# A change to a kernel

A Trainium2 kernel in raw Bass. Each change is traced through the code before it is run; then its result is given, and at the end why.

## The inputs

From the reference program:

~~~python
kernel_name = 'mk_flamingo_gated_d1_seqx_r4_38d104'
~~~

The reference program's inputs, by name, type and shape:

~~~text
x: float32 [32, 128, 512]
ctx_2048: float32 [32, 128, 512]
mask_BxS2_bk0: bool [32, 128]
g_xattn: float32 [1]
g_ffn: float32 [1]
L0_ffn_w_gate: float32 [512, 2048]
L0_ffn_w_up: float32 [512, 2048]
L0_ffn_w_down: float32 [2048, 512]
~~~

## The kernel

This version passes the check below. Parts that the changes do not touch are left out, as marked.

~~~python
from contextlib import ExitStack
import concourse.bass as bass
from concourse import mybir
F32 = mybir.dt.float32
F32R = mybir.dt.float32r
BF16 = mybir.dt.bfloat16
U8 = mybir.dt.uint8
ALU = mybir.AluOpType
ACT = mybir.ActivationFunctionType
AX = mybir.AxisListType
P = 128
B, S, D = 32, 128, 512
M = 128
I = 2048
KC = D // P
GROUP = 4
QS = 4
IQ = I // QS
HALF = 512
TILES = HALF // P
PAIRS = B * S // (2 * HALF)
STEPS = PAIRS * QS
UNITS = 2 * STEPS
BUILT = 2 * QS
PROD = 7
# ... lines 26 to 28 left out
RING = 8
# ... lines 30 to 33 left out
X_TO = (0, 1, 5, 3, 4, 2, 6)
X_AT = {m: i for i, m in enumerate(X_TO)}
CONVERT = {1: (0,), 2: (1,), 3: (2, 3)}
# ... lines 37 to 47 stand in the diff
def flamingo_gated(nc, x, ctx, mask, g_xattn, g_ffn, w_gate, w_up, w_down, out):
    xnT_dram = nc.dram_tensor("xnT_scratch", [PAIRS, P, KC, 2 * HALF], F32).ap()
    x1_dram = nc.dram_tensor("x1_scratch", [B, S, D], F32).ap()
    w_dram = nc.dram_tensor("w_scratch", [BUILT, PROD, P, 8 * P], F32).ap()
    xm_dram = nc.dram_tensor("xm_scratch", [PAIRS - 1, PROD, P, 2, 2, HALF], F32).ap()
    dn_dram = nc.dram_tensor("dn_scratch", [QS, P, 2 * GROUP * D], F32).ap()
    gate_view = w_gate.rearrange("(c p) i -> p c i", p=P)
    up_view = w_up.rearrange("(c p) i -> p c i", p=P)
    raw_dram = nc.dram_tensor("down_scratch", [QS, P, GROUP * D], F32).ap()
    down_view = w_down.rearrange("(q p j) n -> q p (j n)", p=P, j=GROUP)
    out_view = out.rearrange("b s d -> s b d")
    x1_view = x1_dram.rearrange("b s d -> s b d")
    whole = ExitStack()
    with whole:
# ... lines 62 to 64 left out
        class Place:
            def __init__(self, at):
                self.at = at
            def __call__(self, name, shape, dtype, size):
# ... lines 69 to 71 left out
                t = nc.alloc_sbuf_tensor_at(name, shape, dtype, offset=base + self.at)
                self.at += (n + 31) // 32 * 32
                assert self.at <= ARENA, (name, self.at)
# ... lines 75 to 78 left out
        xm = sb("xm", [P, PROD, 2, 2, HALF], F32R, 4)
        w_ring = sb("w_ring", [P, PROD, 2, 2, 2, P], F32R, 4)
# ... lines 81 to 83 left out
        rows = sb("rows", [P, RING, D], F32, 4)
        ffn_gate = sb("ffn_gate", [P, 1], F32, 4)
        shared = sb.at
# ... lines 87 to 120 left out
        hidden = sb("hidden", [P, 2, GROUP, HALF], F32, 4)
        beats = sb("beats", [P, 6, HALF], BF16, 2)
        part = sb("part", [P, 2, HALF], BF16, 2)
        at_hi = sb.at
        h_hi = sb("h_hi", [P, 2, GROUP, HALF], F32R, 4)
        h_lo = sb("h_lo", [P, 2, GROUP, HALF], F32R, 4)
        dn = sb("dn", [P, 2, GROUP, D], F32R, 4)
        x_out = sb("x_out", [P, 2, HALF], F32R, 4)
        h_abs = Place(at_hi)("h_abs", [P, 2, GROUP, HALF], F32, 4)
# ... lines 130 to 152 left out
        x1_stored = [sem(f"x1_stored{k}") for k in range(4)]
# ... lines 154 to 157 left out
        w_loaded = [sem(f"w_loaded{k}") for k in range(PROD)]
# ... lines 159 to 161 left out
        down_copied, dn_raw_loaded, dn_stored, dn_loaded = (
            sem(n) for n in ("down_copied", "dn_raw_loaded", "dn_stored", "dn_loaded"))
        dn_hi_done, dn_lo_done = sem("dn_hi_done"), sem("dn_lo_done")
        made = [sem(f"made{k}") for k in range(PROD)]
        a0_copied, a1_copied, d0_copied = ([sem(f"{n}_copied{e}") for e in range(2)] for n in ("a0", "a1", "d0"))
        c11_done, c12_done, c22_done = ([sem(f"{n}_done{e}") for e in range(2)] for n in ("c11", "c12", "c22"))
        silu0_done, silu1_done = ([sem(f"{n}_done{e}") for e in range(2)] for n in ("silu0", "silu1"))
        h0_done, h1_done = ([sem(f"{n}_done{e}") for e in range(2)] for n in ("h0", "h1"))
        abs_done, beats_done, part_done, diff_done, wins_done, kept_done = (
            sem(n) for n in ("abs_done", "beats_done", "part_done", "diff_done", "wins_done", "kept_done"))
        h_hi_done, h_lo_done = sem("h_hi_done"), sem("h_lo_done")
        y_done, y_added, stored = sem("y_done"), sem("y_added"), sem("stored")
        rows_loaded = [sem(f"rows_loaded{h}") for h in range(2)]
        def x1_row(b):
            return rows[:, b] if b < RING else x1[:, b % 4]
        def load_w_piece(sp, u, blk):
            wait(sp, spread_done, 4 * u + blk)
            view = (gate_view, up_view)[blk // 2]
            q = u // 2
            sp.dma_start(w_raw[:], view[:, 2 * (blk % 2):2 * (blk % 2) + 2, q * IQ:(q + 1) * IQ]
                         ).then_inc(w_raw_loaded, 16)
        def load_x_blk(sp, p, k):
            wait(sp, x_lo_done, 7 * (2 * p + k))
# ... lines 185 to 189 left out
        def spread(act, u, blk):
            act.wait_ge(w_raw_loaded, 16 * (4 * u + blk + 1))
            wait(act, w_lo_done, 7 * u)
            g = u % 2
            nc.scalar.activation(w_blk[:, blk], w_raw[:].rearrange("p c (m j) -> p j c m", j=GROUP)[:, 2 * g:2 * g + 2],
                                 ACT.Copy).then_inc(spread_done, 1)
        def w_high(act, u, k):
            if k in (0, 1, 6):
                act.wait_ge(spread_done, 4 * u + (1, 2, 0, 0, 0, 0, 4)[k])
            else:
                act.wait_ge(sums_done, 4 * u + (0, 0, 3, 1, 2, 4)[k])
            if u > 0:
                act.wait_ge(made[k], 2 * u)
                act.wait_ge(w_stored[k], 16 * u)
            nc.scalar.activation(w_ring[:, k, :, 0], w_blk[:, W_FROM[k]], ACT.Copy).then_inc(w_hi_done, 1)
        def w_low(engine, instructions, u, k):
            engine.wait_ge(w_hi_done, 7 * u + k + 1)
            instructions.tensor_tensor(w_ring[:, k, :, 1], w_blk[:, W_FROM[k]], w_ring[:, k, :, 0].bitcast(F32),
                                       ALU.subtract).then_inc(w_lo_done, 1)
        def w_sum(dve, u, i):
            if i == 0:
                dve.wait_ge(spread_done, 4 * u + 4)
                nc.vector.tensor_tensor(w_blk[:, 4], w_blk[:, 2], w_blk[:, 3], ALU.add).then_inc(sums_done, 1)
            if i == 1:
                dve.wait_ge(sums_done, 4 * u + 1)
                nc.vector.tensor_tensor(w_blk[:, 2], w_blk[:, 0], w_blk[:, 2], ALU.subtract).then_inc(sums_done, 1)
            if i == 2:
                dve.wait_ge(w_lo_done, 7 * u + 1)
                dve.wait_ge(sums_done, 4 * u + 2)
                nc.vector.tensor_tensor(w_blk[:, 0], w_blk[:, 4], w_blk[:, 0], ALU.subtract).then_inc(sums_done, 1)
            if i == 3:
                dve.wait_ge(w_lo_done, 7 * u + 2)
                dve.wait_ge(sums_done, 4 * u + 3)
                nc.vector.tensor_tensor(w_blk[:, 1], w_blk[:, 1], w_blk[:, 0], ALU.subtract).then_inc(sums_done, 1)
# ... lines 224 to 227 left out
        def x_high(act, p, k, i):
# ... lines 229 to 233 left out
            if p > 0:
                wait(act, x_out_stored, 16 * (7 * (n - 2) + i))
            nc.scalar.activation(x_to(p, k, i)[0], x_blk[:, X_FROM[i]], ACT.Copy).then_inc(x_hi_done, 1)
        def x_low(engine, instructions, p, k, i):
            high, low = x_to(p, k, i)
            engine.wait_ge(x_hi_done, 7 * (2 * p + k) + i + 1)
            instructions.tensor_tensor(low, x_blk[:, X_FROM[i]], high.bitcast(F32), ALU.subtract).then_inc(x_lo_done, 1)
        def x_sum(dve, p, k, i):
            n = 2 * p + k
            if i == 3:
                dve.wait_ge(x_lo_done, 7 * n + 1)
                nc.vector.tensor_tensor(x_blk[:, 0], x_blk[:, 1], x_blk[:, 0], ALU.subtract).then_inc(x_sum_done, 1)
            if i == 4:
                dve.wait_ge(x_sum_done, 4 * n + 1)
                nc.vector.tensor_tensor(x_blk[:, 1], x_blk[:, 3], x_blk[:, 1], ALU.subtract).then_inc(x_sum_done, 1)
            if i == 5:
                dve.wait_ge(x_lo_done, 7 * n + 3)
                dve.wait_ge(x_sum_done, 4 * n + 2)
                nc.vector.tensor_tensor(x_blk[:, 3], x_blk[:, 3], x_blk[:, 0], ALU.subtract).then_inc(x_sum_done, 1)
            if i == 6:
# ... lines 254 to 260 stand in the diff
        block = whole.enter_context(nc.Block())
        @block.sync
        def _(sp):
            def load(b):
                wait(sp, av_done, b - RING + 1)
                wait(sp, x1_done, b - RING + 1)
# ... lines 267 to 274 left out
            def x_stored_at(s, point):
                if (at := x_point(s, point)) is not None:
                    store_x(*at)
            def store_w(u, k):
                sp.wait_ge(w_lo_done, 7 * u + k + 1)
                sp.dma_start(w_dram[u, k], w_ring[:, k].rearrange("p e h c m -> p (e h c m)").bitcast(F32)
# ... lines 281 to 289 stand in the diff
                if s < QS:
                    if s == 0:
                        sp.wait_ge(down_copied, 16)
                    else:
# ... lines 294 to 302 stand in the diff
                sp.dma_start(dn_dram[q], dn[:].rearrange("p h j n -> p (h j n)").bitcast(F32)).then_inc(dn_stored, 16)
            def load_xm(p, k):
                sp.wait_ge(made[k], 4 * QS * p)
                if k == 0:
                    sp.wait_ge(x_out_stored, 16 * 14 * p)
                sp.dma_start(xm[:, k].rearrange("p h c n -> p (h c n)").bitcast(F32),
                             xm_dram[p - 1, k].rearrange("p h c n -> p (h c n)")).then_inc(xm_loaded[k], 16)
            def rows_out(p, order):
                h = ORDER[order]
# ... lines 312 to 324 stand in the diff
                    sp.dma_start(mask_in, mask.rearrange("b m -> (b m)").rearrange("(a n) -> a n", a=1)
                                 .to_broadcast([P, B * M])).then_inc(mask_loaded, 16)
                    for n, g in enumerate((g_xattn, g_ffn)):
                        sp.dma_start(gates_in[:, n:n + 1], g.rearrange("(a n) -> a n", a=1)
                                     .to_broadcast([P, 1])).then_inc(gates_loaded, 16)
            load_w_piece(sp, 0, 0)
            for n in range(SLOTS):
                if 0 <= n - 5 < B:
                    if n + 3 < B:
                        load(n + 3)
                    if n - 5 >= RING:
                        sp.wait_ge(x1_done, n - 4)
                        sp.dma_start(x1_dram[n - 5], x1[:, (n - 5) % 4]).then_inc(x1_stored[(n - 5) % 4], 16)
                b = n - LAG
                if b >= 0 and b % TILES == TILES - 1:
                    h = b // TILES
# ... lines 341 to 405 stand in the diff
                    b = B - RING + TILES * h + t
                    sp.dma_start(out_view[:, b], rows[:, TILES * h + t]).then_inc(stored, 16)
            sp.wait_ge(stored, 16 * (2 * (PAIRS - 1) + RING))
        @block.gpsimd
        def _(pool):
# ... lines 411 to 429 left out
            for n in range(SLOTS):
# ... lines 431 to 450 left out
                if n in CONVERT:
                    pool.wait_ge(mask_loaded, 16)
                    for at_m in CONVERT[n]:
# ... lines 454 to 464 stand in the diff
                b = n - 1
                if 0 <= b < B:
                    wait(act, scores_done, b - 1)
# ... lines 468 to 472 left out
                if 0 <= b < B:
                    act.wait_ge(neg_max_done, b + 1)
                    wait(act, pT_done, b - 1)
# ... lines 476 to 478 left out
                if b < B:
                    wait(act, xT_done, b - 1)
# ... lines 481 to 485 left out
                if 0 <= b < B:
                    h = b // TILES
# ... lines 488 to 490 left out
                    if b % TILES == 0:
                        wait(act, xnT_stored[h % 2], 16 * (h // 2))
                    act.wait_ge(nT_done, b + 1)
                    nc.scalar.activation(x1nT[:, h % 2, :, (b % TILES) * P:(b % TILES) * P + P], ps_nT,
                                         ACT.Copy).then_inc(nT_copied, 1)
                b = n - 3
                if 0 <= b < B:
                    act.wait_ge(pT_done, b + 1)
                    wait(act, av_done, b - 1)
                    nc.scalar.activation(probsT[:, b % 2], ps_pT[:, 0:P], ACT.Copy).then_inc(pT_copied, 1)
                if n == 1:
# ... lines 502 to 513 stand in the diff
                act.wait_ge(made[0], 2 * u + e + 1)
                wait(act, h0_done[e], u)
                nc.scalar.activation(cp[:, e, 0], ps_a[e][:], ACT.Copy).then_inc(a0_copied[e], 1)
            def copy_a1(u, e):
                act.wait_ge(made[2], 2 * u + e + 1)
# ... lines 519 to 527 stand in the diff
                nc.scalar.activation(cp[:, e, 0], cp[:, e, 0], ACT.Silu).then_inc(silu0_done[e], 1)
            def silu1(u, e):
                act.wait_ge(c12_done[e], u + 1)
                nc.scalar.activation(cp[:, e, 1], cp[:, e, 1], ACT.Silu).then_inc(silu1_done[e], 1)
# ... lines 532 to 542 stand in the diff
                nc.scalar.activation(dn[:, 0, j], dn[:, 1, j].bitcast(F32), ACT.Copy).then_inc(dn_hi_done, 1)
            def x_high_at(s, point):
                if (at := x_point(s, point)) is not None:
                    x_high(act, *at)
# ... lines 547 to 549 left out
            for k in range(4):
                act.wait_ge(x1_stored[k], 16 * (B - RING) // 4)
# ... lines 552 to 559 stand in the diff
                if s > 0:
# ... lines 561 to 639 stand in the diff
            for n in range(SLOTS):
                if n < B:
# ... lines 642 to 657 left out
                if 0 <= b < B:
                    wait(dve, probs_done, b - 1)
# ... lines 660 to 668 left out
                if 0 <= b < B:
                    dve.wait_ge(out_scale_done, b + 1)
                    dve.wait_ge(av_done, b + 1)
                    if b >= RING + 4:
                        dve.wait_ge(x1_stored[b % 4], 16 * ((b - RING) // 4))
# ... lines 674 to 676 left out
                if 0 <= b < B:
                    wait(dve, nT_done, b - 1)
                    dve.wait_ge(rstd_done[1], b + 1)
                    nc.vector.tensor_scalar(x1n[:, b % 2], x1_row(b), bn_mv[:, 1, b % RING, 0:1],
                                            rstd[:, 1, b % RING:b % RING + 1], ALU.subtract, ALU.mult).then_inc(x1n_done, 1)
# ... lines 682 to 688 left out
                    nc.vector.tensor_scalar(gate_valid[:], valid[:], xattn_gate[:], None, ALU.mult).then_inc(gate_valid_done, 1)
                if n - 1 in W0_AT:
# ... lines 691 to 702 stand in the diff
                dve.wait_ge(made[1], 2 * u + e + 1)
# ... lines 704 to 710 stand in the diff
            def add_c12(u, e):
                dve.wait_ge(made[5], 2 * u + e + 1)
# ... lines 713 to 725 stand in the diff
            def compare(s, order, pairs):
# ... lines 727 to 741 stand in the diff
                nc.vector.tensor_tensor(beats[:, 2:4], beats[:, 2:4], beats[:, 0:2], ALU.subtract).then_inc(diff_done, 1)
                nc.vector.tensor_tensor(part[:], part[:], beats[:, PAIR[0, 3]:PAIR[0, 3] + 1].to_broadcast([P, 2, HALF]),
                                        ALU.add)
                dve.wait_ge(diff_done, hs + 1)
# ... lines 746 to 756 stand in the diff
                                                   ALU.mult).then_inc(kept_done, 1)
# ... lines 758 to 764 stand in the diff
                n = TILES * (2 * s + order) + t
                h = ORDER[order]
                dve.wait_ge(y_done, n + 1)
                if s >= QS and s % QS == 0 and t == 0:
                    dve.wait_ge(rows_loaded[h], 16 * (s // QS))
                row = rows[:, TILES * h + t]
# ... lines 771 to 874 stand in the diff
            for t in range(TILES):
                add_y(s, 1, t)
        @block.tensor
        def _(pe):
            pe.wait_ge(ident_done, 1)
            for n in range(SLOTS):
                b = n - 1
                if 0 <= b < B:
                    pe.wait_ge(ctx_in_loaded[b % RING], 16 * (b // RING + 1))
                    wait(pe, cT_copied, b)
                    for c in range(KC):
                        last = nc.tensor.transpose(ps_cT[:, c], ctx_in[:, b % RING, c * P:(c + 1) * P], ident[:])
                    last.then_inc(cT_done, 1)
                    pe.wait_ge(xn_done, b + 1)
                    wait(pe, xT_copied, b)
                    for c in range(KC):
                        last = nc.tensor.transpose(ps_xT[:, c], xn[:, b % 2, c * P:(c + 1) * P], ident[:])
                    last.then_inc(xT_done, 1)
                b = n - 2
                if 0 <= b < B:
                    pe.wait_ge(xT_copied, b + 1)
                    pe.wait_ge(cT_copied, b + 1)
                    wait(pe, neg_scores_done, b - 1)
                    for c in range(KC):
                        last = nc.tensor.matmul(ps_sc[b % 2][:, 0:M], xnT[:, b % 2, c], ctxT[:, b % 2, c],
                                                start=(c == 0), stop=(c == KC - 1))
                    last.then_inc(scores_done, 1)
                b = n - 7
                if 0 <= b < B:
                    pe.wait_ge(x1n_done, b + 1)
                    wait(pe, nT_copied, b)
                    for c in range(KC):
                        last = nc.tensor.transpose(ps_nT[:, c], x1n[:, b % 2, c * P:(c + 1) * P], ident[:])
                    last.then_inc(nT_done, 1)
                b = n - 4
                if 0 <= b < B:
                    pe.wait_ge(pT_copied, b + 1)
                    wait(pe, x1_done, b - 1)
# ... lines 913 to 915 left out
                if 0 <= b < B:
                    pe.wait_ge(probs_done, b + 1)
                    wait(pe, pT_copied, b)
                    nc.tensor.transpose(ps_pT[:, 0:P], probs[:, b % 2], ident[:]).then_inc(pT_done, 1)
            bank = (ps_a, ps_c, ps_a, ps_d, ps_a, ps_d, ps_a)
            def product(u, k, e):
                p = u // (2 * QS)
# ... lines 923 to 930 stand in the diff
                        pe.wait_ge(xm_loaded[k], 16 * p)
                if k == 0:
                    wait(pe, h0_done[e], u)
                    if u == 0:
                        pe.wait_ge((xT_copied, cT_copied)[e], B)
                if k == 1:
                    wait(pe, c11_done[e], u)
# ... lines 938 to 941 left out
                if k == 3:
                    wait(pe, c12_done[e], u)
# ... lines 944 to 951 left out
                to = bank[k][e][:]
                begins = k in (0, 1, 3)
                for c in range(2):
                    nc.tensor.matmul(to, w_ring[:, k, e, 0, c], xm[:, k, 0, c], start=begins and c == 0, stop=False,
                                     skip_group_check=not begins)
                    nc.tensor.matmul(to, w_ring[:, k, e, 0, c], xm[:, k, 1, c], start=False, stop=False,
                                     skip_group_check=not begins)
                    last = nc.tensor.matmul(to, w_ring[:, k, e, 1, c], xm[:, k, 0, c], start=False, stop=c == 1,
                                            skip_group_check=not begins)
                last.then_inc(made[k], 1)
            def down(s, order):
                hs = 2 * s + order
# ... lines 964 to 971 stand in the diff
                    if n < 2:
# ... lines 973 to 984 stand in the diff
                    for e in range(2):
                        product(u, k, e)
                if u >= 2:
                    down(u // 2 - 1, u % 2)
            down(STEPS - 1, 0)
            down(STEPS - 1, 1)
# ... lines 991 to 1005 left out
~~~

## The check

Each version is built for the chip and then run in the instruction-level simulator with its race detector on. The run must end, and the outputs must be finite and agree with the reference within bounds. A version can fail by a data race, a semaphore race, a deadlock, NaN or inf, wrong values, a read of memory that it has not written, or a refusal by the build. The simulator fills memory that was never written with NaN and refuses most reads of bytes that still belong to an earlier tile.

## Change 1, to the kernel above

~~~diff
--- before.py
+++ after.py
@@ -37,11 +37,26 @@
 KEEP = {0: (2, ALU.is_ge, 2.0), 1: (0, ALU.is_ge, 1.0), 2: (1, ALU.is_le, 0.0), 3: (3, ALU.is_le, 1.0)}
 PAIR = {(0, 1): 0, (2, 3): 1, (1, 3): 2, (0, 2): 3, (1, 2): 4, (0, 3): 5}
 ORDER = (1, 0)
-SPREAD0 = {2: 0, 3: 1, 4: 2, 5: 3}
-W0_AT = {6: 0, 7: 1, 9: 2, 10: 3, 11: 4, 12: 5, 13: 6}
-S0_AT = {6: (0, 1), 8: (2,), 9: (3,)}
-SPREAD1 = {15: 0, 16: 1, 17: 2, 18: 3}
-X0_AT = {17 + i: (0, i) for i in range(7)} | {26 + i: (1, i) for i in range(7)}
+PIECE_AT = {4: (0, 1), 7: (0, 2), 10: (0, 3), 13: (1, 0), 21: (1, 1), 24: (1, 2), 27: (1, 3), 30: (2, 0)}
+SPREAD_AT = {3: (0, 0), 6: (0, 1), 9: (0, 2), 12: (0, 3), 20: (1, 0), 23: (1, 1), 26: (1, 2), 29: (1, 3)}
+SUM_AT = {13: ((0, 0), (0, 1)), 14: ((0, 2),), 15: ((0, 3),), 30: ((1, 0), (1, 1))}
+W0_AT = {5: 0, 8: 1, 14: 2, 15: 3, 16: 4, 17: 5, 18: 6}
+X0_AT = {19 + i: (0, i) for i in range(7)} | {29 + i: (1, i) for i in range(7)}
+def weights_of(u):
+    at = u % (2 * QS)
+    return at if u // (2 * QS) % 2 == 0 else 2 * QS - 1 - at
+def tile_of(u, e):
+    return 2 * (weights_of(u) % 2) + e
+def unit_of(s, j):
+    return 2 * s + (j // 2 if s // QS % 2 == 0 else 1 - j // 2)
+def kept_order(s):
+    return (0, 1, 2, 3) if (s + 1) // QS % 2 == 0 else (2, 3, 0, 1)
+def kept_count(s, order, j):
+    return GROUP * (2 * s + order) + kept_order(s).index(j) + 1
+def abs_place(s, order, j):
+    return unit_of(s, j) % 2 * 2 + j % 2 if order == 0 else j
+RELOADED = [u for u in range(BUILT, UNITS) if u % BUILT]
+DN_RELOADED = [s for s in range(QS, STEPS) if s % QS]
 def wait(engine, semaphore, value):
     if value > 0:
         engine.wait_ge(semaphore, value)
@@ -254,7 +269,7 @@
                 dve.wait_ge(x_sum_done, 4 * n + 3)
                 nc.vector.tensor_tensor(x_blk[:, 2], x_blk[:, 2], x_blk[:, 3], ALU.subtract).then_inc(x_sum_done, 1)
         def x_point(s, point):
-            n = 5 * (s % QS) + point
+            n = 4 * (s % QS) + point
             if s // QS == PAIRS - 1 or n >= 14:
                 return None
             return s // QS + 1, n // 7, n % 7
@@ -281,9 +296,9 @@
                              ).then_inc(w_stored[k], 16)
             def load_w(u, k):
                 sp.wait_ge(made[k], 2 * u)
-                if u == BUILT:
+                if u == RELOADED[0]:
                     sp.wait_ge(w_stored[k], 16 * BUILT)
-                sp.dma_start(w_ring[:, k].rearrange("p e h c m -> p (e h c m)").bitcast(F32), w_dram[u % BUILT, k]
+                sp.dma_start(w_ring[:, k].rearrange("p e h c m -> p (e h c m)").bitcast(F32), w_dram[weights_of(u), k]
                              ).then_inc(w_loaded[k], 16)
             def load_dn(s):
                 wait(sp, y_done, 2 * TILES * s)
@@ -294,9 +309,9 @@
                         sp.wait_ge(dn_stored, 16 * s)
                     sp.dma_start(dn[:, 1].rearrange("p j n -> p (j n)").bitcast(F32), raw_dram[s]).then_inc(dn_raw_loaded, 16)
                 else:
-                    if s == QS:
+                    if s == DN_RELOADED[0]:
                         sp.wait_ge(dn_stored, 16 * QS)
-                    sp.dma_start(dn[:].rearrange("p h j n -> p (h j n)").bitcast(F32), dn_dram[s % QS]
+                    sp.dma_start(dn[:].rearrange("p h j n -> p (h j n)").bitcast(F32), dn_dram[weights_of(2 * s) // 2]
                                  ).then_inc(dn_loaded, 16)
             def store_dn(q):
                 sp.wait_ge(dn_lo_done, GROUP * (q + 1))
@@ -312,13 +327,14 @@
                 b = RING * p + TILES * h
                 sp.wait_ge(y_added, TILES * (2 * (QS * p + QS - 1) + order + 1))
                 sp.dma_start(out_view[:, b:b + TILES], rows[:, TILES * h:TILES * h + TILES]).then_inc(stored, 16)
-                if p + 1 < PAIRS:
-                    sp.wait_ge(stored, 16 * (2 * p + order + 1))
-                    if p == 0 and order == 0:
-                        for k in range(4):
-                            sp.wait_ge(x1_stored[k], 16 * (B - RING) // 4)
-                    sp.dma_start(rows[:, TILES * h:TILES * h + TILES], x1_view[:, b + RING:b + RING + TILES]
-                                 ).then_inc(rows_loaded[h], 16)
+            def rows_in(p, order):
+                h = ORDER[order]
+                b = RING * p + TILES * h
+                sp.wait_ge(stored, 16 * (2 * (p - 1) + order + 1))
+                if p == 1 and order == 0:
+                    for k in range(4):
+                        sp.wait_ge(x1_stored[k], 16 * (B - RING) // 4)
+                sp.dma_start(rows[:, TILES * h:TILES * h + TILES], x1_view[:, b:b + TILES]).then_inc(rows_loaded[h], 16)
             for b in range(RING):
                 load(b)
                 if b == 1:
@@ -341,65 +357,55 @@
                     sp.wait_ge(nT_copied, b + 1)
                     sp.dma_start(xnT_dram[h // 2, :, :, (h % 2) * HALF:(h % 2) * HALF + HALF], x1nT[:, h % 2]
                                  ).then_inc(xnT_stored[h % 2], 16)
-                if n in SPREAD0 and n - 2 < 3:
-                    load_w_piece(sp, 0, n - 1)
+                if n in PIECE_AT:
+                    load_w_piece(sp, *PIECE_AT[n])
                 if n - 1 in W0_AT:
                     store_w(0, W0_AT[n - 1])
-                if n in SPREAD1:
-                    load_w_piece(sp, 1, SPREAD1[n])
                 if n == 16:
                     load_x_blk(sp, 0, 0)
-                if n == 24:
+                if n == 27:
                     load_x_blk(sp, 0, 1)
             load_x_blk(sp, 1, 0)
-            load_w_piece(sp, 2, 0)
             sp.dma_start(raw_dram, down_view).then_inc(down_copied, 16)
             for s in range(STEPS):
                 p = s // QS
-                u = 2 * s + 1
-                if u < BUILT:
-                    if s > 0:
-                        for blk in range(1, 4):
-                            load_w_piece(sp, u, blk)
-                        if u + 1 < BUILT:
-                            load_w_piece(sp, u + 1, 0)
-                    for k in range(PROD):
-                        store_w(u, k)
-                else:
-                    for k in range(PROD):
-                        load_w(u, k)
-                if 0 < s <= QS:
-                    store_dn(s - 1)
-                if s % QS == 0 and s > 0:
-                    rows_out(p - 1, 0)
-                x_stored_at(s, 0)
-                u = 2 * s + 2
-                if u < BUILT:
-                    x_stored_at(s, 1)
-                    for blk in range(1, 4):
-                        load_w_piece(sp, u, blk)
-                    load_w_piece(sp, u + 1, 0)
-                    x_stored_at(s, 2)
-                    store_w(u, 0)
-                    store_w(u, 1)
-                    x_stored_at(s, 3)
-                    for k in range(2, PROD):
-                        store_w(u, k)
-                else:
-                    for k in range(PROD):
-                        if k in (2, 5):
-                            x_stored_at(s, (k + 1) // 3)
-                        if u < UNITS:
-                            load_w(u, k)
-                        if (s + 1) % QS == 0 and p + 1 < PAIRS:
-                            load_xm(p + 1, k)
-                    x_stored_at(s, 3)
-                x_stored_at(s, 4)
-                if s % QS == 0 and s > 0:
-                    rows_out(p - 1, 1)
+                for half in range(2):
+                    u = 2 * s + half
+                    built = u + 1 < BUILT
+                    if built:
+                        if u > 0:
+                            load_w_piece(sp, u + 1, 1)
+                        x_stored_at(s, 2 * half)
+                        if u > 0:
+                            load_w_piece(sp, u + 1, 2)
+                            load_w_piece(sp, u + 1, 3)
+                            if u + 2 < BUILT:
+                                load_w_piece(sp, u + 2, 0)
+                        x_stored_at(s, 2 * half + 1)
+                        store_w(u + 1, 0)
+                        store_w(u + 1, 1)
+                    else:
+                        for k in range(PROD):
+                            if u + 1 in RELOADED:
+                                load_w(u + 1, k)
+                            elif u + 1 < UNITS:
+                                load_xm(p + 1, k)
+                            if k == 3:
+                                x_stored_at(s, 2 * half)
+                                if s % QS == 1 and p > 0:
+                                    rows_in(p, half)
+                        x_stored_at(s, 2 * half + 1)
+                    if half == 0 and 0 < s <= QS:
+                        store_dn(s - 1)
+                    if half == 1 and (s < QS or s in DN_RELOADED):
+                        load_dn(s)
+                    if built:
+                        for k in range(2, PROD):
+                            store_w(u + 1, k)
+                    if s % QS == 0 and p > 0:
+                        rows_out(p - 1, half)
                 if s % QS == QS - 1 and p < PAIRS - 2:
                     load_x_blk(sp, p + 2, 0)
-                load_dn(s)
             for order, h in enumerate(ORDER):
                 for t in range(TILES):
                     sp.wait_ge(y_added, 2 * TILES * (STEPS - 1) + TILES * order + t + 1)
@@ -454,11 +460,16 @@
                         part_m = slice(at_m * RING * M, (at_m + 1) * RING * M)
                         nc.gpsimd.tensor_scalar(mask_neg[:, part_m], mask_in[:, part_m], -BIG, BIG, ALU.mult,
                                                 ALU.add).then_inc(mask_neg_done, 1)
-            for q in range(QS):
-                for j in range(GROUP):
-                    pool.wait_ge(dn_hi_done, GROUP * q + j + 1)
-                    nc.gpsimd.tensor_tensor(dn[:, 1, j], dn[:, 1, j].bitcast(F32), dn[:, 0, j].bitcast(F32),
-                                            ALU.subtract).then_inc(dn_lo_done, 1)
+            for s in range(QS + 1):
+                if s > 0:
+                    for j in range(GROUP):
+                        pool.wait_ge(dn_hi_done, GROUP * (s - 1) + j + 1)
+                        nc.gpsimd.tensor_tensor(dn[:, 1, j], dn[:, 1, j].bitcast(F32), dn[:, 0, j].bitcast(F32),
+                                                ALU.subtract).then_inc(dn_lo_done, 1)
+                for u in (2 * s + 1, 2 * s + 2):
+                    if u < BUILT:
+                        for k in range(PROD):
+                            w_low(pool, nc.gpsimd, u, k)
         @block.scalar
         def _(act):
             for n in range(SLOTS):
@@ -502,12 +513,10 @@
                     act.wait_ge(gates_loaded, 32)
                     nc.scalar.activation(xattn_gate[:], gates_in[:, 0:1], ACT.Tanh).then_inc(gates_done, 1)
                     nc.scalar.activation(ffn_gate[:], gates_in[:, 1:2], ACT.Tanh).then_inc(gates_done, 1)
-                if n in SPREAD0:
-                    spread(act, 0, SPREAD0[n])
+                if n in SPREAD_AT:
+                    spread(act, *SPREAD_AT[n])
                 if n in W0_AT:
                     w_high(act, 0, W0_AT[n])
-                if n in SPREAD1:
-                    spread(act, 1, SPREAD1[n])
                 if n in X0_AT:
                     x_high(act, 0, *X0_AT[n])
             def copy_a0(u, e):
@@ -519,9 +528,9 @@
                 wait(act, h1_done[e], u)
                 nc.scalar.activation(cp[:, e, 1], ps_a[e][:], ACT.Copy).then_inc(a1_copied[e], 1)
             def copy_d0(u, e):
-                j, s = 2 * (u % 2) + e, u // 2
+                j, s = tile_of(u, e), u // 2
                 act.wait_ge(made[3], 2 * u + e + 1)
-                wait(act, h_lo_done, GROUP * 2 * (s - 1) + j + 1)
+                wait(act, h_lo_done, kept_count(s - 1, 0, j) if s > 0 else 0)
                 nc.scalar.activation(hidden[:, 1, j], ps_d[e][:], ACT.Copy).then_inc(d0_copied[e], 1)
             def silu0(u, e):
                 act.wait_ge(c11_done[e], u + 1)
@@ -532,11 +541,11 @@
             def absolute(s, order, j):
                 h = ORDER[order]
                 wait(act, y_done, TILES * (2 * s + order - 1))
-                act.wait_ge((h0_done, h1_done)[h][j % 2], 2 * s + j // 2 + 1)
+                act.wait_ge((h0_done, h1_done)[h][j % 2], unit_of(s, j) + 1)
                 nc.scalar.activation(h_abs[:, h, j], hidden[:, h, j], ACT.Abs).then_inc(abs_done, 1)
             def h_high(s, order, j):
                 h = ORDER[order]
-                act.wait_ge(kept_done, GROUP * (2 * s + order) + j + 1)
+                act.wait_ge(kept_done, kept_count(s, order, j))
                 nc.scalar.activation(h_hi[:, h, j], hidden[:, h, j], ACT.Copy).then_inc(h_hi_done, 1)
             def dn_high(q, j):
                 act.wait_ge(dn_raw_loaded, 16 * (q + 1))
@@ -552,8 +561,12 @@
             for k in range(2):
                 act.wait_ge(xnT_stored[k], 16 * PAIRS)
             for s in range(STEPS):
+                first, second = (0, 1), (2, 3)
+                if s // QS % 2:
+                    first, second = second, first
                 u = 2 * s
                 building = u + 1 < BUILT
+                tiles = kept_order(s - 1)
                 if s > 0:
                     absolute(s - 1, 1, 0)
                 copy_a0(u, 0)
@@ -561,79 +574,84 @@
                     absolute(s - 1, 1, 1)
                 copy_a0(u, 1)
                 if s > 0:
-                    h_high(s - 1, 0, 0)
-                    h_high(s - 1, 0, 1)
+                    for j in tiles[:2]:
+                        h_high(s - 1, 0, j)
                     absolute(s - 1, 1, 2)
                     absolute(s - 1, 1, 3)
-                    h_high(s - 1, 0, 2)
-                    h_high(s - 1, 0, 3)
-                if 0 < s <= QS:
-                    for j in range(GROUP):
-                        dn_high(s - 1, j)
+                    for j in tiles[2:]:
+                        h_high(s - 1, 0, j)
                 silu0(u, 0)
                 silu0(u, 1)
                 if building and s > 0:
                     spread(act, u + 1, 0)
                 copy_a1(u, 0)
-                if building and s > 0:
-                    spread(act, u + 1, 1)
                 copy_a1(u, 1)
+                x_high_at(s, 0)
+                if 0 < s <= QS:
+                    dn_high(s - 1, 0)
+                    dn_high(s - 1, 1)
                 copy_d0(u, 0)
-                if building and s > 0:
-                    spread(act, u + 1, 2)
+                if 0 < s <= QS:
+                    dn_high(s - 1, 2)
+                    dn_high(s - 1, 3)
                 copy_d0(u, 1)
-                if building and s > 0:
-                    spread(act, u + 1, 3)
                 if building:
+                    if s > 0:
+                        spread(act, u + 1, 1)
                     w_high(act, u + 1, 0)
-                    w_high(act, u + 1, 1)
-                if s > 0:
-                    for j in range(GROUP):
+                if s > 0:
+                    for j in tiles[:2]:
                         h_high(s - 1, 1, j)
                 silu1(u, 0)
                 silu1(u, 1)
                 if building:
+                    if s > 0:
+                        spread(act, u + 1, 2)
+                    w_high(act, u + 1, 1)
+                x_high_at(s, 1)
+                if s > 0:
+                    for j in tiles[2:]:
+                        h_high(s - 1, 1, j)
+                if building:
+                    if s > 0:
+                        spread(act, u + 1, 3)
                     for k in range(2, PROD):
                         w_high(act, u + 1, k)
-                x_high_at(s, 0)
                 u = 2 * s + 1
                 building = u + 1 < BUILT
                 copy_a0(u, 0)
                 copy_a0(u, 1)
-                absolute(s, 0, 0)
-                absolute(s, 0, 1)
+                for j in first:
+                    absolute(s, 0, j)
                 silu0(u, 0)
                 silu0(u, 1)
-                x_high_at(s, 1)
                 if building:
                     spread(act, u + 1, 0)
                 copy_a1(u, 0)
+                copy_a1(u, 1)
+                x_high_at(s, 2)
+                copy_d0(u, 0)
+                copy_d0(u, 1)
                 if building:
                     spread(act, u + 1, 1)
-                copy_a1(u, 1)
-                copy_d0(u, 0)
+                    w_high(act, u + 1, 0)
+                silu1(u, 0)
+                silu1(u, 1)
                 if building:
                     spread(act, u + 1, 2)
-                copy_d0(u, 1)
-                x_high_at(s, 2)
+                    w_high(act, u + 1, 1)
+                for j in second:
+                    absolute(s, 0, j)
+                x_high_at(s, 3)
                 if building:
                     spread(act, u + 1, 3)
-                    w_high(act, u + 1, 0)
-                    w_high(act, u + 1, 1)
-                silu1(u, 0)
-                silu1(u, 1)
-                x_high_at(s, 3)
-                absolute(s, 0, 2)
-                absolute(s, 0, 3)
-                if building:
                     for k in range(2, PROD):
                         w_high(act, u + 1, k)
-                x_high_at(s, 4)
-            for j in range(GROUP):
+            for j in kept_order(STEPS - 1):
                 h_high(STEPS - 1, 0, j)
             for j in range(GROUP):
                 absolute(STEPS - 1, 1, j)
-            for j in range(GROUP):
+            for j in kept_order(STEPS - 1):
                 h_high(STEPS - 1, 1, j)
         @block.vector
         def _(dve):
@@ -691,12 +709,9 @@
                     w_low(dve, nc.vector, 0, W0_AT[n - 1])
                 if n - 1 in X0_AT:
                     x_low(dve, nc.vector, 0, *X0_AT[n - 1])
-                if n in S0_AT:
-                    for i in S0_AT[n]:
-                        w_sum(dve, 0, i)
-                if n == 19:
-                    w_sum(dve, 1, 0)
-                    w_sum(dve, 1, 1)
+                if n in SUM_AT:
+                    for u, i in SUM_AT[n]:
+                        w_sum(dve, u, i)
                 if n + 1 in X0_AT:
                     x_sum(dve, 0, *X0_AT[n + 1])
             def add_c11(u, e):
@@ -704,7 +719,7 @@
                 dve.wait_ge(a0_copied[e], u + 1)
                 nc.vector.tensor_tensor(cp[:, e, 0], ps_c[e][:], cp[:, e, 0], ALU.add).then_inc(c11_done[e], 1)
             def add_c22(u, e):
-                j = 2 * (u % 2) + e
+                j = tile_of(u, e)
                 dve.wait_ge(made[4], 2 * u + e + 1)
                 dve.wait_ge(d0_copied[e], u + 1)
                 nc.vector.tensor_tensor(hidden[:, 1, j], ps_a[e][:], hidden[:, 1, j], ALU.add).then_inc(c22_done[e], 1)
@@ -713,13 +728,13 @@
                 dve.wait_ge(a1_copied[e], u + 1)
                 nc.vector.tensor_tensor(cp[:, e, 1], ps_d[e][:], cp[:, e, 1], ALU.add).then_inc(c12_done[e], 1)
             def gated0(u, e):
-                j = 2 * (u % 2) + e
+                j = tile_of(u, e)
                 dve.wait_ge(made[6], 2 * u + e + 1)
                 dve.wait_ge(silu0_done[e], u + 1)
-                wait(dve, h_lo_done, GROUP * (2 * (u // 2) - 1) + j + 1)
+                wait(dve, h_lo_done, kept_count(u // 2 - 1, 1, j) if u > 1 else 0)
                 nc.vector.tensor_tensor(hidden[:, 0, j], ps_a[e][:], cp[:, e, 0], ALU.mult).then_inc(h0_done[e], 1)
             def gated1(u, e):
-                j = 2 * (u % 2) + e
+                j = tile_of(u, e)
                 dve.wait_ge(silu1_done[e], u + 1)
                 dve.wait_ge(c22_done[e], u + 1)
                 nc.vector.tensor_tensor(hidden[:, 1, j], hidden[:, 1, j], cp[:, e, 1], ALU.mult).then_inc(h1_done[e], 1)
@@ -727,15 +742,14 @@
                 hs = 2 * s + order
                 h = ORDER[order]
                 for i, j in pairs:
-                    dve.wait_ge(abs_done, GROUP * hs + j + 1)
+                    dve.wait_ge(abs_done, GROUP * hs + max(abs_place(s, order, i), abs_place(s, order, j)) + 1)
                     wait(dve, kept_done, GROUP * hs)
-                    last = nc.vector.tensor_tensor(beats[:, PAIR[i, j]], h_abs[:, h, i], h_abs[:, h, j], ALU.is_ge)
-                    if (i, j) == (2, 3):
-                        last.then_inc(beats_done, 1)
-            FIRST, REST = ((0, 1),), ((0, 2), (1, 2), (0, 3), (1, 3), (2, 3))
+                    nc.vector.tensor_tensor(beats[:, PAIR[i, j]], h_abs[:, h, i], h_abs[:, h, j],
+                                            ALU.is_ge).then_inc(beats_done, 1)
+            REST = ((0, 2), (1, 2), (0, 3), (1, 3))
             def count_wins(s, order):
                 hs = 2 * s + order
-                dve.wait_ge(beats_done, hs + 1)
+                dve.wait_ge(beats_done, 6 * (hs + 1))
                 nc.vector.tensor_tensor(part[:, 0], beats[:, PAIR[0, 1]], beats[:, PAIR[0, 2]], ALU.add)
                 nc.vector.tensor_tensor(part[:, 1], beats[:, PAIR[1, 3]], beats[:, PAIR[2, 3]], ALU.add).then_inc(part_done, 1)
                 dve.wait_ge(part_done, hs + 1)
@@ -746,11 +760,11 @@
                 nc.vector.tensor_tensor(beats[:, 2:4], beats[:, 2:4],
                                         beats[:, PAIR[1, 2]:PAIR[1, 2] + 1].to_broadcast([P, 2, HALF]),
                                         ALU.add).then_inc(wins_done, 1)
-            def keep(s, order):
+            def keep(s, order, tiles):
                 hs = 2 * s + order
                 h = ORDER[order]
                 dve.wait_ge(wins_done, hs + 1)
-                for j in range(GROUP):
+                for j in tiles:
                     at, test, bound = KEEP[j]
                     wins = (beats[:, 2], beats[:, 3], part[:, 0], part[:, 1])[at]
                     nc.vector.scalar_tensor_tensor(hidden[:, h, j], wins, bound, hidden[:, h, j], test,
@@ -758,7 +772,7 @@
             def h_low(s, order, j):
                 hs = 2 * s + order
                 h = ORDER[order]
-                dve.wait_ge(h_hi_done, GROUP * hs + j + 1)
+                dve.wait_ge(h_hi_done, kept_count(s, order, j))
                 nc.vector.tensor_tensor(h_lo[:, h, j], hidden[:, h, j], h_hi[:, h, j].bitcast(F32),
                                         ALU.subtract).then_inc(h_lo_done, 1)
             def add_y(s, order, t):
@@ -771,104 +785,93 @@
                 nc.vector.scalar_tensor_tensor(row, ps_y[n % 2][:], ffn_gate[:], row, ALU.mult, ALU.add).then_inc(y_added, 1)
             def x_low_at(s, point):
                 if (at := x_point(s, point)) is not None:
-                    x_sum(dve, *at)
-                    x_low(dve, nc.vector, *at)
+                    p, k, i = at
+                    x_low(dve, nc.vector, p, k, i)
+                    x_sum(dve, p, k, i + 1)
             for s in range(STEPS):
+                first, second = ((0, 1),), ((2, 3),)
+                if s // QS % 2:
+                    first, second = second, first
                 u = 2 * s
                 building = u + 1 < BUILT
-                if s > 0:
-                    keep(s - 1, 0)
+                tiles = kept_order(s - 1)
+                if s > 0:
+                    keep(s - 1, 0, tiles)
                 add_c11(u, 0)
                 add_c11(u, 1)
                 if s > 0:
-                    for j in range(GROUP):
+                    for j in tiles:
                         h_low(s - 1, 0, j)
-                    compare(s - 1, 1, FIRST + REST)
+                    compare(s - 1, 1, first + second + REST)
+                x_low_at(s, 0)
                 add_c22(u, 0)
                 add_c22(u, 1)
                 if s > 0:
                     count_wins(s - 1, 1)
+                    keep(s - 1, 1, tiles[:2])
                 add_c12(u, 0)
                 add_c12(u, 1)
                 if s > 0:
-                    keep(s - 1, 1)
-                    for j in range(GROUP):
+                    for j in tiles[:2]:
                         h_low(s - 1, 1, j)
                 gated0(u, 0)
                 gated1(u, 0)
                 gated0(u, 1)
                 gated1(u, 1)
+                if s > 0:
+                    add_y(s - 1, 0, 0)
+                    keep(s - 1, 1, tiles[2:])
+                    add_y(s - 1, 0, 1)
+                x_low_at(s, 1)
                 if building and s > 0:
                     w_sum(dve, u + 1, 0)
                     w_sum(dve, u + 1, 1)
-                if s > 0:
-                    add_y(s - 1, 0, 0)
                 if building:
-                    w_low(dve, nc.vector, u + 1, 0)
                     w_sum(dve, u + 1, 2)
-                    w_low(dve, nc.vector, u + 1, 1)
                     w_sum(dve, u + 1, 3)
                 if s > 0:
-                    add_y(s - 1, 0, 1)
-                if building:
-                    w_low(dve, nc.vector, u + 1, 2)
-                    w_low(dve, nc.vector, u + 1, 3)
-                if s > 0:
                     add_y(s - 1, 0, 2)
-                if building:
-                    w_low(dve, nc.vector, u + 1, 4)
-                    w_low(dve, nc.vector, u + 1, 5)
-                    w_low(dve, nc.vector, u + 1, 6)
-                if s > 0:
+                    for j in tiles[2:]:
+                        h_low(s - 1, 1, j)
                     add_y(s - 1, 0, 3)
-                x_low_at(s, 0)
                 u = 2 * s + 1
                 building = u + 1 < BUILT
                 add_c11(u, 0)
                 add_c11(u, 1)
-                compare(s, 0, FIRST)
-                x_low_at(s, 1)
+                compare(s, 0, first)
+                x_low_at(s, 2)
                 add_c22(u, 0)
                 add_c22(u, 1)
-                x_low_at(s, 2)
                 add_c12(u, 0)
                 add_c12(u, 1)
-                if building:
-                    w_sum(dve, u + 1, 0)
-                    w_sum(dve, u + 1, 1)
-                    w_low(dve, nc.vector, u + 1, 0)
-                    w_sum(dve, u + 1, 2)
-                    w_low(dve, nc.vector, u + 1, 1)
-                    w_sum(dve, u + 1, 3)
                 gated0(u, 0)
                 gated1(u, 0)
                 gated0(u, 1)
                 gated1(u, 1)
+                if s > 0:
+                    add_y(s - 1, 1, 0)
+                compare(s, 0, REST[:2])
                 x_low_at(s, 3)
                 if s > 0:
-                    add_y(s - 1, 1, 0)
-                compare(s, 0, REST[:3])
-                if s > 0:
                     add_y(s - 1, 1, 1)
-                compare(s, 0, REST[3:])
+                if building:
+                    for i in range(4):
+                        w_sum(dve, u + 1, i)
+                compare(s, 0, REST[2:] + second)
                 if s > 0:
                     add_y(s - 1, 1, 2)
                 count_wins(s, 0)
                 if s > 0:
                     add_y(s - 1, 1, 3)
-                if building:
-                    for k in range(2, PROD):
-                        w_low(dve, nc.vector, u + 1, k)
-                x_low_at(s, 4)
             s = STEPS - 1
-            keep(s, 0)
-            for j in range(GROUP):
+            keep(s, 0, kept_order(s))
+            for j in kept_order(s):
                 h_low(s, 0, j)
-            compare(s, 1, FIRST + REST)
+            compare(s, 1, ((0, 1),) + REST + ((2, 3),))
             count_wins(s, 1)
-            keep(s, 1)
+            keep(s, 1, kept_order(s))
             add_y(s, 0, 0)
-            for j in range(GROUP):
+            for j in kept_order(s):
                 h_low(s, 1, j)
             for t in range(1, TILES):
                 add_y(s, 0, t)
@@ -923,8 +926,8 @@
                 if e == 0:
                     if u < BUILT:
                         pe.wait_ge(w_lo_done, 7 * u + k + 1)
-                    else:
-                        pe.wait_ge(w_loaded[k], 16 * (u - BUILT + 1))
+                    elif u in RELOADED:
+                        pe.wait_ge(w_loaded[k], 16 * (RELOADED.index(u) + 1))
                     if u == 0:
                         pe.wait_ge(x_lo_done, 7 + X_AT[k] + 1)
                     elif u % (2 * QS) == 0:
@@ -964,8 +967,8 @@
                 h = ORDER[order]
                 if s < QS:
                     pe.wait_ge(dn_lo_done, GROUP * (s + 1))
-                else:
-                    pe.wait_ge(dn_loaded, 16 * (s - QS + 1))
+                elif s in DN_RELOADED:
+                    pe.wait_ge(dn_loaded, 16 * (DN_RELOADED.index(s) + 1))
                 for t in range(TILES):
                     n = TILES * hs + t
                     wait(pe, y_added, n - 1)
@@ -973,12 +976,12 @@
                         pe.wait_ge(x1_done, B)
                     at = slice(t * P, (t + 1) * P)
                     to = ps_y[n % 2][:]
-                    for j in range(GROUP):
+                    for at_j, j in enumerate(kept_order(s)):
                         if t == 0:
-                            pe.wait_ge(h_lo_done, GROUP * hs + j + 1)
-                        nc.tensor.matmul(to, h_hi[:, h, j, at], dn[:, 0, j], start=j == 0, stop=False)
+                            pe.wait_ge(h_lo_done, kept_count(s, order, j))
+                        nc.tensor.matmul(to, h_hi[:, h, j, at], dn[:, 0, j], start=at_j == 0, stop=False)
                         nc.tensor.matmul(to, h_hi[:, h, j, at], dn[:, 1, j], start=False, stop=False)
-                        last = nc.tensor.matmul(to, h_lo[:, h, j, at], dn[:, 0, j], start=False, stop=j == GROUP - 1)
+                        last = nc.tensor.matmul(to, h_lo[:, h, j, at], dn[:, 0, j], start=False, stop=at_j == GROUP - 1)
                     last.then_inc(y_done, 1)
             for u in range(UNITS):
                 for k in range(PROD):
~~~

### Trace

1. Hunks in diff order.
 - Tables: PIECE_AT, SPREAD_AT, SUM_AT, W0_AT and X0_AT re-time the warm-up. `weights_of`, `tile_of`, `unit_of`, `kept_order`, `kept_count`, `abs_place`, RELOADED and DN_RELOADED are new.
 - `x_point`: 4 points per step instead of 5.
 - `load_w`, `load_dn`: new DRAM index into w_scratch and dn_scratch; units 8, 16, 24 and steps 4, 8, 12 are not reloaded.
 - `rows_out` loses its reload; `rows_in` is new (rows, `stored`, `rows_loaded`).
 - SP warm-up and step loop are rewritten.
 - Pool takes `w_low` for units 1 to 7 (w_ring, w_blk, `w_lo_done`).
 - ACT and DVE: tile order of hidden, h_abs, h_hi, h_lo; waits on `h_lo_done`, `kept_done`, `abs_done`; `beats_done` now counts 6 per compare.
 - PE: waits on `w_loaded`, `dn_loaded`, `h_lo_done`; tile order in `down`.

2. Constants: PAIRS = 4, STEPS = 16, UNITS = 32, BUILT = 8. `weights_of(7)` = 7 and `weights_of(8)` = 7; `weights_of(15)` = 0 and `weights_of(16)` = 0; 23 and 24 both give 7. Does skipping the reload leave the right weights? Yes. For dn, `weights_of(2 * s) // 2` gives 3 at s = 3 and s = 4, then 2 at s = 5, and 0 at s = 7 and 8. RELOADED has 21 entries and each has one `load_w`, so `RELOADED.index(u) + 1` matches the count. Closed.

3. Does the tile number agree with the weights? Unit 8 uses weights 7, so `tile_of` gives 2 and 3; `spread` put group g = 1 there. `unit_of(4, 2)` = 8 and `unit_of(4, 0)` = 9, so `absolute` waits for the right unit. ACT issues `first` = (2, 3) at s = 4, and `abs_place(4, 0, 2)` = 0. `kept_order(3)` = (2, 3, 0, 1), used alike by `keep`, `h_high`, `h_low` and `down`. `gated0(8, 0)` waits `kept_count(3, 1, 2)` = 4*7 + 1 = 29, which `h_low(3, 1, 2)` gives just before. Closed.

4. Warm-up. `load_w_piece(0, 1)` at n = 4 waits for one spread, issued by ACT at n = 3. Piece (1, 0) at n = 13 waits 4, given at n = 12. `spread(1, 0)` at n = 20 waits `w_lo_done` 7; the last is DVE's at n = 19. `w_high(0, 2)` at n = 14 needs `sums_done` 3, which DVE reaches at n = 14 with `w_lo_done` 1 already there. The second x block is loaded at n = 27, after the seventh `x_low` at DVE n = 26. Closed.

5. `w_lo_done` is now incremented by DVE (unit 0) and Pool (units 1 to 7). Can the two mix? Pool's first `w_low` waits `w_hi_done` 8, which needs `w_high(1, 0)`, which needs `spread(1, 0)`, which has `wait(act, w_lo_done, 7 * u)` = 7. All DVE increments come first. GpSimd touches only SBUF here, which is legal.

6. Cycles in a building step, s = 1, u = 2. ACT spreads (3, 0); SP then loads piece (3, 1), stores x point 0, and loads (3, 2) after `spread(3, 1)`. `x_high_at(s, 1)` needs the store of point 0, already reached by SP. Pool does `dn_lo` of quarter 0 before unit 3: `dn_high(0, j)` stands before `w_high(3, 0)` on ACT, and its raw load came at s = 0, half 1. `w_sum(3, 2)` waits Pool's first low, available. No cycle.

7. x points: 14 over n = 4*(s % 4) + point end at s % 4 = 3, points 0 and 1, stored in half 0. `load_xm` stands in half 1 and waits `16 * 14 * p`. `x_low` then `x_sum(i + 1)` keeps DVE's old sequence of operations. Closed.

8. `beats_done`: six increments per compare, all DVE, and `count_wins` waits `6 * (hs + 1)`. h_abs lies on h_hi; `absolute` still waits `y_done` for the down two halves back, and `h_high` follows `kept_done`. Closed.

9. dn at s = 5: `load_dn` waits `y_done` 40, that is down(4, 1) at the end of unit 11, and unit 12's weights were asked for before it. No cycle; at most one dn load is in flight.

10. `stored`. Before, `rows_out(p, 0)` issued its DMA and at once did `sp.wait_ge(stored, 16 * (2 * p + order + 1))`, so the next out DMA began only after the previous one had landed. Now at s = 4 `if s % QS == 0 and p > 0: rows_out(p - 1, half)` issues `rows_out(0, 0)` in half 0 and `rows_out(0, 1)` in half 1; each ends `.then_inc(stored, 16)`. Does any wait on `stored` stand between them? `rows_out` holds only `sp.wait_ge(y_added, ...)`; the load, x store and dn lines in between wait on other semaphores. None.

11. The next wait on it is at s = 5, half 0, k = 3: `rows_in(1, 0)` does `sp.wait_ge(stored, 16 * (2 * (p - 1) + order + 1))` = 16, with up to 32 coming from two DMAs. The Trainium skill's DMA page says that a DMA's engines each post their own +1, that issue from one engine gives no FIFO completion, and that with two in flight on one semaphore the wait can pass on the later one's early increments. Could a time gap close it? A gap in time is not an order.

12. Consequence: if no wait orders the two, 16 can be, for example, 10 from the first and 6 from the second. Then `rows[:, 4:8]` (h = ORDER[0] = 1) is overwritten by the load from x1 while `rows_out(0, 0)` may still read it. The same pattern returns at s = 9 (wait 48 with 64 possible) and s = 13. For order 1 the wait is 32, the full sum of what has been issued, and is clean.

13. Other shared DMA counts: `x_out_stored` is serialised by the wait in `x_high`, `w_loaded[k]` by `made[k]`, `w_raw_loaded` by `spread_done`, and `rows_loaded` is one per h. Only `stored` has lost its direct wait.

14. add_y(4, 0, 0) runs on DVE after the gates of unit 10; `rows_in(1, 0)` needs `made[0..3]` of unit 10, x point 0, `stored` at 16 and `x1_stored`, all earlier. No.

15. Weighing: tile order, reloads and Pool's new work close. The wait for 16 on `stored` with two store DMAs issued is present on every schedule, likely as an unordered pair of increments, first met at s = 5. The possible overwrite of `rows` follows from that same wait, so the semaphore race is the root and the likeliest report. The forecast is a semaphore race.

Verdict before the run: it fails with a semaphore race (chance of passing: 10 in 100).

### Result

The version passed the check. It also gave the right result on a Trainium2 chip.

## Why change 1 passed

A near version deadlocked:

~~~text
DeadlockException: Deadlock detected!
simulate(): machine quiescent with 31 timeline(s) still parked — deadlock:
  core 0 I-10006: parked on SemWait { wait: SyncWait { sync_type: semaphore, id: 213, ant_name: Some("c22_done0"), wait_mode: sem_ge_imm, wait_value: Some(10), wait_reg: None }, receive_overhead_ns: 29 }
  core 0 I-13762: parked on SemWait { wait: SyncWait { sync_type: semaphore, id: 96, ant_name: Some("barrier_Pool_Activation_PE_DVE_SP_gather"), wait_mode: sem_ge_imm, wait_value: Some(4), wait_reg: None }, receive_overhead_ns: 8 }
[cut]
~~~

From that version to this one:

~~~diff
--- before.py
+++ after.py
@@ -54,4 +54,6 @@
 def kept_count(s, order, j):
     return GROUP * (2 * s + order) + kept_order(s).index(j) + 1
+def abs_place(s, order, j):
+    return unit_of(s, j) % 2 * 2 + j % 2 if order == 0 else j
 RELOADED = [u for u in range(BUILT, UNITS) if u % BUILT]
 DN_RELOADED = [s for s in range(QS, STEPS) if s % QS]
@@ -741,5 +743,5 @@
                 h = ORDER[order]
                 for i, j in pairs:
-                    dve.wait_ge(abs_done, GROUP * hs + j + 1)
+                    dve.wait_ge(abs_done, GROUP * hs + max(abs_place(s, order, i), abs_place(s, order, j)) + 1)
                     wait(dve, kept_done, GROUP * hs)
                     nc.vector.tensor_tensor(beats[:, PAIR[i, j]], h_abs[:, h, i], h_abs[:, h, j],
~~~

The easiest place to break is the comparison at s = 4, where the tile order turns round. There `first` is (2, 3) and `unit_of(4, 2)` is 8. ACT issues only those two `absolute` calls before `silu0`, `copy_a1`, `copy_d0` and `silu1` of unit 9; tiles 0 and 1 follow as `second`.

`compare(4, 0, first)` has hs = 8. `abs_place` gives 0 and 1 for tiles 2 and 3, so DVE waits for 32 + 1 + 1 = 34, which those two calls supply.

The near version waited for `GROUP * hs + j + 1`, up to 36. The last two increments need `h1_done` of unit 9, from `gated1`, which DVE issues after `add_c22` and so after that same `compare`. That is a cycle. The message agrees: `c22_done0` awaited at 10 is u + 1 for u = 9. The parked instruction is not named by engine; likely PE, before product 6 reuses `ps_a`. This rule comes from the code: a count must follow the order of issue.

The `stored` wait of 16 was not reported. The two stores do share a semaphore, but the load follows the store on the same SP queue. Both have 128 partitions outermost, so likely the same engine serves each partition, and the DMA page says that a completed later descriptor implies an earlier one has finished reading. Why the detector is silent is not shown.

The trace in hindsight. Steps 12 and 15 went wrong. Steps 10 and 11 correctly saw two `stored` DMAs issued before `sp.wait_ge(stored, 16 * (2 * (p - 1) + order + 1))`, with no wait on `stored` between them. Step 12 then assumed that the load can overwrite `rows` during the read, and step 15 took the two increments for an unordered pair. In step 12 the DMA page's sentence that an earlier descriptor has finished reading, though not writing, when a later one completes was not set against this write-after-read on one queue. The stores also stand a whole unit apart: the second comes after `load_w(10, k)`, which waits `made[k]` at 20. That wait at 20 alone is spacing, not an order. Neither the pass nor one chip run proves every schedule.

Step 3 found `abs_place(4, 0, 2)` = 0 but never carried it into the wait in `compare`; step 8 checked only `beats_done` and the overlay. The value 34 against ACT's two issued calls was the check that mattered.

To carry over. When a change reverses the order in which one engine issues tiles, recompute every cumulative wait as place in issue order, at the first reversed step. Before calling a shared DMA count fatal, ask whether the waits already passed show that the first DMA has landed, also through the full count of a later DMA on the same queue and engines.
